# A change to a kernel

A Trainium2 kernel in Tile. Each change is traced through the code before it is run; then its result is given, and at the end why.

## The inputs

The reference program's inputs, by name, type and shape:

~~~text
x: float32 [2, 64, 64, 256]
L0_conv_mh_in_proj_w: float32 [1024, 256]
L0_conv_mh_conv_w: float32 [512, 4]
L0_conv_mh_conv_b: float32 [512]
L0_conv_mh_x_proj_w: float32 [48, 512]
L0_conv_mh_dt_w: float32 [512, 16]
L0_conv_mh_dt_b: float32 [512]
L0_conv_mh_A_log: float32 [512, 16]
L0_conv_mh_D: float32 [512]
L0_conv_mh_out_w: float32 [256, 512]
L0_conv_mv_in_proj_w: float32 [1024, 256]
L0_conv_mv_conv_w: float32 [512, 4]
L0_conv_mv_conv_b: float32 [512]
L0_conv_mv_x_proj_w: float32 [48, 512]
L0_conv_mv_dt_w: float32 [512, 16]
L0_conv_mv_dt_b: float32 [512]
L0_conv_mv_A_log: float32 [512, 16]
L0_conv_mv_D: float32 [512]
L0_conv_mv_out_w: float32 [256, 512]
L0_conv_fc_w: float32 [256, 1024]
L0_conv_fc_b: float32 [256]
L1_conv_t_norm_w: float32 [2, 256]
L1_conv_t_Win: float32 [2, 256, 1160]
L1_conv_t_Wconv: float32 [2, 640, 4]
L1_conv_t_bconv: float32 [2, 640]
L1_conv_t_dt_bias: float32 [2, 8]
L1_conv_t_A_log: float32 [2, 8]
L1_conv_t_D: float32 [2, 8]
L1_conv_t_gn_w: float32 [2, 512]
L1_conv_t_Wout: float32 [2, 512, 256]
L1_conv_b_norm_w: float32 [2, 256]
L1_conv_b_Win: float32 [2, 256, 1160]
L1_conv_b_Wconv: float32 [2, 640, 4]
L1_conv_b_bconv: float32 [2, 640]
L1_conv_b_dt_bias: float32 [2, 8]
L1_conv_b_A_log: float32 [2, 8]
L1_conv_b_D: float32 [2, 8]
L1_conv_b_gn_w: float32 [2, 512]
L1_conv_b_Wout: float32 [2, 512, 256]
~~~

## The kernel

This version passes the check below. Parts that the changes do not touch are left out, as marked.

~~~python
from contextlib import ExitStack
import concourse.bass as bass
import concourse.tile as tile
from concourse import mybir
from concourse.masks import make_identity
from concourse._compat import with_exitstack
F32 = mybir.dt.float32
AF = mybir.ActivationFunctionType
ALU = mybir.AluOpType
PSUM = bass.MemoryType.PSUM
P = 128
C = 256
KT = C // P
L = 64
NTOK = L * L
DI = 512
CT = DI // P
NS0 = 16
RANK = 16
NX = RANK + 2 * NS0
TAPS = 4
NH = 8
NS1 = 64
PROJ = 2 * DI + 2 * NS1 + NH
SB = 4
TB = SB * L
NBLK = NTOK // TB
V = 2 * TB
NPAIR = SB // 2
LOG_EXP = "natural_log_exp_and_others"
G8 = 8
BG = 2
def seq_view(t, axis, i):
    if axis == "h":
        return t[:, :, i * TB : (i + 1) * TB].rearrange("p k (s l) -> p k s l", l=L)
    return t.rearrange("p k (h w) -> p k w h", w=L)[:, :, i * SB : (i + 1) * SB, :]
def seqs(ap):
    return ap.rearrange("p (s l) -> p s l", l=L)
class Consts:
    def __init__(self, nc, pool):
        def tile_(shape, name):
            return pool.tile(shape, F32, name=name, tag=name)
        self.ident = tile_([P, P], "ident")
        make_identity(nc, self.ident)
        self.eps_gn = tile_([P, 1], "eps_gn")
        nc.gpsimd.memset(self.eps_gn, 1e-5)
        self.eps_rms = tile_([P, 1], "eps_rms")
        nc.gpsimd.memset(self.eps_rms, 1e-6)
        self.one = tile_([P, 1], "one")
        nc.gpsimd.memset(self.one, 1.0)
        self.mean_c = tile_([P, P], "mean_c")
        nc.gpsimd.memset(self.mean_c, 1.0 / C)
        self.mean_di = tile_([P, P], "mean_di")
        nc.gpsimd.memset(self.mean_di, 1.0 / DI)
        self.gavg = tile_([P, P], "gavg")
        nc.gpsimd.memset(self.gavg, 1.0 / G8)
        for base, mult, step in ((0, 1, -G8), (G8 - 1, -1, G8)):
            nc.gpsimd.affine_select(
                out=self.gavg,
                in_=self.gavg,
# ... lines 61 to 63 left out
                pattern=[[step, P // G8], [0, G8]],
                channel_multiplier=mult,
            )
        self.after = tile_([P, P], "after")
        self.before = tile_([P, P], "before")
        for t, mult in ((self.after, 1), (self.before, -1)):
            nc.gpsimd.memset(t, 1.0)
            nc.gpsimd.affine_select(
                out=t,
                in_=t,
                compare_op=ALU.is_gt,
                fill=0.0,
                base=0,
                pattern=[[-mult, P]],
                channel_multiplier=mult,
            )
        nc.gpsimd.memset(self.after[L:P, 0:L], 0.0)
        nc.gpsimd.memset(self.before[0:L, L:P], 0.0)
        self.upto = tile_([P, L], "upto")
        self.from_ = tile_([P, L], "from_")
        self.twice = tile_([P, L], "twice")
        for t, mult in ((self.upto, -1), (self.from_, 1)):
            nc.gpsimd.memset(t, 1.0)
            for q in range(2):
                rows = t[q * L : (q + 1) * L, :]
                nc.gpsimd.affine_select(
                    out=rows,
                    in_=rows,
                    compare_op=ALU.is_ge,
                    fill=0.0,
                    base=0,
                    pattern=[[-mult, L]],
                    channel_multiplier=mult,
                )
        for q in range(2):
            rows = slice(q * L, (q + 1) * L)
            nc.vector.tensor_scalar(
                self.twice[rows, :], self.ident[rows, rows], 1.0, None, ALU.add
            )
def group_norm(nc, k, pool, psum, src):
    n = NTOK // 512
    stats = pool.tile([P, KT, n, 6], F32, name="gn_stats")
    moments = pool.tile([P, KT, 2], F32, name="gn_moments")
    for kt in range(KT):
        for j in range(n):
            nc.vector.bn_stats(stats[:, kt, j, :], src[:, kt, j * 512 : (j + 1) * 512])
        nc.vector.bn_aggr(moments[:, kt, :], stats[:, kt, :, :].rearrange("p n s -> p (n s)"))
    mean = pool.tile([P, KT], F32, name="gn_mean")
    nc.vector.tensor_copy(mean, moments[:, :, 0])
    pm = psum.tile([P, 512], F32, name="ps_mm")
    nc.tensor.matmul(pm[:, 0:KT], lhsT=k.gavg, rhs=mean, start=True, stop=True)
    gmean = pool.tile([P, KT], F32, name="gn_gmean")
    nc.vector.tensor_copy(gmean, pm[:, 0:KT])
    spread = pool.tile([P, KT], F32, name="gn_spread")
    nc.vector.tensor_sub(spread, mean, gmean)
    nc.vector.tensor_mul(spread, spread, spread)
    nc.vector.tensor_add(spread, spread, moments[:, :, 1])
    pv = psum.tile([P, 512], F32, name="ps_mm")
    nc.tensor.matmul(pv[:, 0:KT], lhsT=k.gavg, rhs=spread, start=True, stop=True)
    std = pool.tile([P, KT], F32, name="gn_std")
    nc.scalar.activation(std, pv[:, 0:KT], AF.Sqrt, bias=k.eps_gn)
    scale = pool.tile([P, KT], F32, name="gn_scale")
    nc.vector.reciprocal(scale, std)
    shift = pool.tile([P, KT], F32, name="gn_shift")
    nc.vector.scalar_tensor_tensor(shift, gmean, -1.0, scale, ALU.mult, ALU.mult)
    return scale, shift
def layer0(tc, k, d, X, Y):
    nc = tc.nc
    with ExitStack() as ctx:
        small = ctx.enter_context(tc.tile_pool(name="l0_small", bufs=2))
        wp = ctx.enter_context(tc.tile_pool(name="l0_w", bufs=1))
        one = ctx.enter_context(tc.tile_pool(name="l0_one", bufs=1))
        two = ctx.enter_context(tc.tile_pool(name="l0_two", bufs=2))
        bcp = ctx.enter_context(tc.tile_pool(name="l0_bc", bufs=8))
        dram = ctx.enter_context(tc.tile_pool(name="l0_dram", bufs=3, space=bass.MemoryType.DRAM))
        ps_h = ctx.enter_context(tc.tile_pool(name="l0_ps_h", bufs=2, space=PSUM))
        ps_y = ctx.enter_context(tc.tile_pool(name="l0_ps_y", bufs=1, space=PSUM))
        ps_mm = ctx.enter_context(tc.tile_pool(name="l0_ps_mm", bufs=2, space=PSUM))
        def act(*args, **kwargs):
            tc.keep_in_program_order(nc.scalar.activation(*args, **kwargs))
        gscale, gshift = group_norm(nc, k, small, ps_mm, X)
        zeros = one.tile([P, CT * SB], F32, name="zeros")
        nc.vector.memset(zeros, 0.0)
        for axis, m, part in (("h", "mh", 2), ("v", "mv", 0)):
            w_in = wp.tile([P, KT, 2 * DI], F32, name="w_in")
            nc.sync.dma_start(out=w_in, in_=d[m + "_in_w"])
            w_x = wp.tile([P, CT, NX], F32, name="w_x")
            nc.sync.dma_start(out=w_x, in_=d[m + "_x_w"])
            w_dt = wp.tile([RANK, DI], F32, name="w_dt")
            nc.sync.dma_start(out=w_dt, in_=d[m + "_dt_w"])
            cols = wp.tile([P, CT, TAPS + 3 + NS0], F32, name="cols")
            nc.sync.dma_start(out=cols, in_=d[m + "_cols"])
            fcb = wp.tile([P, KT], F32, name="fcb")
            nc.sync.dma_start(out=fcb, in_=d["fc_b"])
            conv_w, conv_b = cols[:, :, 0:TAPS], cols[:, :, TAPS : TAPS + 1]
            dt_b, skip = cols[:, :, TAPS + 1 : TAPS + 2], cols[:, :, TAPS + 2 : TAPS + 3]
            neg_a = wp.tile([P, CT, NS0], F32, name="neg_a")
            act(neg_a, cols[:, :, TAPS + 3 :], AF.Exp)
            nc.vector.tensor_scalar(neg_a, neg_a, -1.0, None, ALU.mult)
            diag_w = wp.tile([P, CT, TAPS, P], F32, name="diag_w")
            diag_d = wp.tile([P, CT, P], F32, name="diag_d")
            for c in range(CT):
                for j in range(TAPS):
                    nc.gpsimd.tensor_scalar(
                        diag_w[:, c, j, :], k.ident, conv_w[:, c, j : j + 1], None, ALU.mult
                    )
                nc.gpsimd.tensor_scalar(diag_d[:, c, :], k.ident, skip[:, c, :], None, ALU.mult)
            out_w = two.tile([P, KT, DI], F32, name="prod")
            nc.sync.dma_start(out=out_w, in_=d[m + "_out_w"])
            fc_w = two.tile([P, 2, KT, C], F32, name="prod")
            nc.sync.dma_start(out=fc_w, in_=d["fc_w"][:, part : part + 2, :, :])
            w_out = wp.tile([P, CT, 2, C], F32, name="w_out")
            for c in range(CT):
                pw = ps_mm.tile([P, 512], F32, name="ps_mm")
                for j in range(2):
                    for kt in range(KT):
                        nc.tensor.matmul(
                            pw[:, j * C : (j + 1) * C],
                            lhsT=out_w[:, kt, c * P : (c + 1) * P],
# ... lines 183 to 185 left out
                        )
                act(w_out[:, c, :, :].rearrange("p j n -> p (j n)"), pw, AF.Copy)
            def project(i, blk):
                xs = seq_view(X, axis, i)
                xn = one.tile([P, KT, TB], F32, name="xn")
                for kt in range(KT):
                    nc.gpsimd.tensor_scalar(
                        seqs(xn[:, kt, :]),
                        xs[:, kt, :, :],
                        gscale[:, kt : kt + 1],
                        gshift[:, kt : kt + 1],
                        ALU.mult,
                        ALU.add,
                    )
                blk["xi"] = one.tile([P, CT, TB], F32, name="xi")
                blk["gate"] = two.tile([P, CT, TB], F32, name="gate")
                for pair in range(CT):
                    pp = ps_mm.tile([P, 512], F32, name="ps_mm")
                    for j in range(2):
                        mt = 2 * pair + j
                        for kt in range(KT):
                            nc.tensor.matmul(
                                pp[:, j * TB : (j + 1) * TB],
                                lhsT=w_in[:, kt, mt * P : (mt + 1) * P],
                                rhs=xn[:, kt, :],
                                start=kt == 0,
                                stop=kt == KT - 1,
                            )
                    yield
                    half = slice(2 * (pair % 2), 2 * (pair % 2) + 2)
                    dst = blk["xi" if pair < CT // 2 else "gate"]
                    act(dst[:, half, :].rearrange("p c t -> p (c t)"), pp, AF.Copy)
            def front(i, dr, blk, st):
                if dr == 0:
                    yield from project(i, blk)
                xi = blk["xi"]
                xc = two.tile([P, CT, TB], F32, name="xc")
                for c0 in range(0, CT, 2):
                    pc = ps_mm.tile([P, 512], F32, name="ps_mm")
                    for c in (c0, c0 + 1):
                        ps = pc[:, (c - c0) * TB : (c - c0 + 1) * TB]
                        pss, xis = seqs(ps), seqs(xi[:, c, :])
                        nc.tensor.matmul(
                            ps,
                            lhsT=diag_w[:, c, TAPS - 1, :],
                            rhs=xi[:, c, :],
                            start=True,
                            stop=False,
                        )
                        for j in range(1, TAPS):
                            to, of = slice(j, L), slice(0, L - j)
                            if dr:
                                to, of = of, to
                            nc.tensor.matmul(
                                pss[:, :, to],
                                lhsT=diag_w[:, c, TAPS - 1 - j, :],
                                rhs=xis[:, :, of],
                                start=False,
                                stop=j == TAPS - 1,
                            )
                    yield
                    for c in (c0, c0 + 1):
                        pss = seqs(pc[:, (c - c0) * TB : (c - c0 + 1) * TB])
                        act(
                            seqs(xc[:, c, :]),
                            pss[:, :, ::-1] if dr else pss,
                            AF.Identity,
                            bias=conv_b[:, c, :],
                        )
                act(xc, xc, AF.Silu)
                if dr == 0:
                    act(blk["gate"], blk["gate"], AF.Silu)
                tc.keep_in_program_order(nc.scalar.preload_act_table_set(LOG_EXP))
                px = ps_mm.tile([P, 512], F32, name="ps_mm")
                for c in range(CT):
                    nc.tensor.matmul(
                        px[:NX, :TB],
                        lhsT=w_x[:, c, :],
                        rhs=xc[:, c, :],
                        start=c == 0,
                        stop=c == CT - 1,
                    )
                yield
                dbc = two.tile([NX, TB], F32, name="dbc")
                act(dbc, px[:NX, :TB], AF.Copy)
                rows = dram.tile([1, 2, NS0, TB], F32, name="bc_rows")
                nc.sync.dma_start(
                    out=rows.rearrange("o k n t -> (o k n) t"), in_=dbc[RANK:NX, :]
                )
                groups = []
                for g in range(NS0 // BG):
                    bc = bcp.tile([P, 2, BG, TB], F32, name="bc")
                    nc.sync.dma_start(
                        out=bc,
                        in_=rows[:, :, g * BG : (g + 1) * BG, :].to_broadcast([P, 2, BG, TB]),
                    )
                    groups.append(bc)
                dt = two.tile([P, CT, TB], F32, name="dt")
                dtx = two.tile([P, CT, TB], F32, name="dtx")
                for c0 in range(0, CT, 2):
                    pd = ps_mm.tile([P, 512], F32, name="ps_mm")
                    for c in (c0, c0 + 1):
                        nc.tensor.matmul(
                            pd[:, (c - c0) * TB : (c - c0 + 1) * TB],
                            lhsT=w_dt[:, c * P : (c + 1) * P],
                            rhs=dbc[:RANK, :],
                            start=True,
                            stop=True,
                        )
                    yield
                    for c in (c0, c0 + 1):
                        ps = pd[:, (c - c0) * TB : (c - c0 + 1) * TB]
                        act(dtx[:, c, :], ps, AF.Abs, bias=dt_b[:, c, :])
                        act(dt[:, c, :], ps, AF.Relu, bias=dt_b[:, c, :])
                act(dtx, dtx, AF.Exp, scale=-1.0)
                act(dtx, dtx, AF.Ln, bias=k.one)
                nc.gpsimd.tensor_add(dt, dt, dtx)
                nc.gpsimd.tensor_mul(dtx, dt, xc)
                st.update(xc=xc, gate=blk["gate"], dt=dt, dtx=dtx, groups=groups)
            def prepare(st, n):
                h = ps_h.tile([P, CT, TB], F32, name="ps_h")
                hs = h.rearrange("p c (s l) -> p c s l", l=L)
                dts = st["dt"].rearrange("p c (s l) -> p c s l", l=L)
                for c in range(CT):
                    act(
                        hs[:, c, :, 1:],
                        dts[:, c, :, 1:],
                        AF.Exp,
                        scale=neg_a[:, c, n : n + 1],
                    )
                act(hs[:, :, :, 0], zeros.rearrange("p (c s) -> p c s", s=SB), AF.Copy)
                b = two.tile([P, CT, TB], F32, name="b")
                b_n = st["groups"][n // BG][:, 0, n % BG, :]
                nc.gpsimd.tensor_mul(b, st["dtx"], b_n.unsqueeze(1).to_broadcast([P, CT, TB]))
                return h, b
            def gated(st, dr, y):
                yg = two.tile([P, CT, TB], F32, name="yg")
                ys = y.rearrange("p c (s l) -> p c s l", l=L)
                nc.vector.tensor_mul(
                    yg.rearrange("p c (s l) -> p c s l", l=L),
                    ys[:, :, :, ::-1] if dr else ys,
                    st["gate"].rearrange("p c (s l) -> p c s l", l=L),
                )
                return yg
            def back(i, ygs):
                po = ps_mm.tile([P, 512], F32, name="ps_mm")
                for o in range(KT):
                    for c in range(CT):
                        for j in range(2):
                            nc.tensor.matmul(
                                po[:, o * TB : (o + 1) * TB],
                                lhsT=w_out[:, c, j, o * P : (o + 1) * P],
                                rhs=ygs[j][:, c, :],
                                start=c == 0 and j == 0,
                                stop=c == CT - 1 and j == 1,
                            )
                pos = po.rearrange("p (o s l) -> p o s l", o=KT, l=L)
                xs, out = seq_view(X, axis, i), seq_view(Y, axis, i)
                for o in range(KT):
                    if axis == "h":
                        nc.vector.scalar_tensor_tensor(
                            out[:, o], pos[:, o], fcb[:, o : o + 1], xs[:, o], ALU.add, ALU.add
                        )
                    else:
                        nc.vector.tensor_add(out[:, o], pos[:, o], out[:, o])
            units = [(i, dr) for i in range(NBLK) for dr in range(2)]
            blk, st, ygs = {}, {}, []
            for _ in front(0, 0, blk, st):
                pass
            ready = prepare(st, 0)
            finish = lambda: None
            for u, (i, dr) in enumerate(units):
                following = {}
                ahead = iter(())
                if u + 1 < len(units):
                    if units[u + 1][1] == 0:
                        blk = {}
                    ahead = front(*units[u + 1], blk, following)
                y = None
                for n in range(NS0):
                    h, b = ready
                    if n + 1 < NS0:
                        ready = prepare(st, n + 1)
                    else:
                        for _ in ahead:
                            pass
                        if following:
                            ready = prepare(following, 0)
                    hf = h.rearrange("p c t -> p (c t)")
                    nc.vector.tensor_tensor_scan(
                        hf, hf, b.rearrange("p c t -> p (c t)"), 0.0, ALU.mult, ALU.add
                    )
                    prod = two.tile([P, CT, TB], F32, name="prod")
                    c_n = st["groups"][n // BG][:, 1, n % BG, :]
                    nc.vector.tensor_mul(prod, h, c_n.unsqueeze(1).to_broadcast([P, CT, TB]))
                    if n == 0:
                        finish()
                        y = ps_y.tile([P, CT, TB], F32, name="ps_y")
                        for c in range(CT):
                            nc.tensor.matmul(
                                y[:, c, :],
                                lhsT=diag_d[:, c, :],
                                rhs=st["xc"][:, c, :],
                                start=c % 2 == 0,
                                stop=False,
                            )
                    for c in range(0, CT, 2):
                        nc.tensor.matmul(
                            y[:, c : c + 2, :],
                            lhsT=k.ident,
                            rhs=prod[:, c : c + 2, :],
                            start=False,
                            stop=n == NS0 - 1,
                        )
                    next(ahead, None)
                def finish(st=st, y=y, i=i, dr=dr):
                    ygs.append(gated(st, dr, y))
                    if dr:
                        back(i, ygs)
                        ygs.clear()
                st = following
            finish()
def layer1(tc, k, d, U, Y, out):
    nc = tc.nc
    with ExitStack() as ctx:
        small = ctx.enter_context(tc.tile_pool(name="l1_small", bufs=2))
        wp = ctx.enter_context(tc.tile_pool(name="l1_w", bufs=2))
        two = ctx.enter_context(tc.tile_pool(name="l1_two", bufs=2))
        ps_mm = ctx.enter_context(tc.tile_pool(name="l1_ps_mm", bufs=2, space=PSUM))
        ps_seg = ctx.enter_context(tc.tile_pool(name="l1_ps_seg", bufs=2, space=PSUM))
        ps_tr = ctx.enter_context(tc.tile_pool(name="l1_ps_tr", bufs=1, space=PSUM))
        ps_g = ctx.enter_context(tc.tile_pool(name="l1_ps_g", bufs=1, space=PSUM))
        ps_y = ctx.enter_context(tc.tile_pool(name="l1_ps_y", bufs=1, space=PSUM))
        def act(*args, **kwargs):
            tc.keep_in_program_order(nc.scalar.activation(*args, **kwargs))
        gscale, gshift = group_norm(nc, k, small, ps_mm, Y)
        for j in range(NTOK // 512):
            for kt in range(KT):
                t = slice(j * 512, (j + 1) * 512)
                nc.vector.tensor_scalar(
                    U[:, kt, t],
                    Y[:, kt, t],
                    gscale[:, kt : kt + 1],
                    gshift[:, kt : kt + 1],
                    ALU.mult,
                    ALU.add,
                )
        for call in range(4):
            ax, li = "tb"[call % 2], call // 2
            axis = "vh"[call % 2]
            w_in = wp.tile([P, KT, PROJ], F32, name="w_in")
            nc.sync.dma_start(out=w_in, in_=d[ax + "_Win"][li])
            w_out = wp.tile([P, CT, C], F32, name="w_out")
            nc.sync.dma_start(out=w_out, in_=d[ax + "_Wout"][li])
            norm_w = wp.tile([P, KT], F32, name="norm_w")
            nc.sync.dma_start(out=norm_w, in_=d[ax + "_norm_w"][li])
            cols = wp.tile([P, CT, TAPS + 3], F32, name="cols")
            nc.sync.dma_start(out=cols, in_=d[ax + "_cols"][li])
            bc_cols = wp.tile([NS1, 2, TAPS + 1], F32, name="bc_cols")
            nc.sync.dma_start(out=bc_cols, in_=d[ax + "_bc_cols"][li])
            heads = wp.tile([P, 2, NH], F32, name="heads")
            nc.sync.dma_start(out=heads, in_=d[ax + "_heads"][li : li + 1].to_broadcast([P, 2, NH]))
            for kt in range(KT):
                nc.vector.tensor_scalar(
                    w_in[:, kt, :], w_in[:, kt, :], norm_w[:, kt : kt + 1], None, ALU.mult
                )
            diag_d = wp.tile([P, CT, P], F32, name="diag_d")
            for c in range(CT):
                nc.vector.tensor_scalar(
                    w_out[:, c, :], w_out[:, c, :], cols[:, c, TAPS + 2 : TAPS + 3], None, ALU.mult
                )
                nc.gpsimd.tensor_scalar(
                    diag_d[:, c, :], k.ident, cols[:, c, TAPS + 1 : TAPS + 2], None, ALU.mult
                )
            neg_a = wp.tile([P, NH], F32, name="neg_a")
            tc.keep_in_program_order(nc.scalar.preload_act_table_set(LOG_EXP))
            act(neg_a, heads[:, 1, :], AF.Exp)
            nc.vector.tensor_scalar(neg_a, neg_a, -1.0, None, ALU.mult)
            def head(i, st):
                us = seq_view(U, axis, i)
                sq = two.tile([P, KT, TB], F32, name="sq")
                act(sq.rearrange("p k (s l) -> p k s l", l=L), us, AF.Square)
                rms = root_mean(sq, k.mean_c)
                xn = two.tile([P, KT, TB], F32, name="xn")
# ... lines 470 to 472 left out
                conv = two.tile([P, CT, TB], F32, name="conv")
                conv_bc = two.tile([NS1, 2, TB], F32, name="conv_bc")
                for pair in range(CT // 2):
                    yield
                    pp = ps_mm.tile([P, 512], F32, name="ps_mm")
# ... lines 478 to 482 left out
                pp = ps_mm.tile([P, 512], F32, name="ps_mm")
# ... lines 484 to 487 left out
                st.update(conv=conv, conv_bc=conv_bc)
            def project(ps, xn, col, width):
                for kt in range(KT):
                    nc.tensor.matmul(
                        ps,
                        lhsT=w_in[:, kt, col : col + width],
                        rhs=xn[:, kt, :],
                        start=kt == 0,
                        stop=kt == KT - 1,
                    )
            def causal_conv(dst, ps, w):
                dsts, pss = seqs(dst), seqs(ps)
                nc.vector.tensor_scalar(
# ... lines 501 to 511 left out
            def root_mean(sq, mean):
                n = sq.shape[1]
                pm = ps_mm.tile([P, 512], F32, name="ps_mm")
                for c in range(n):
                    nc.tensor.matmul(
                        pm[:, :TB], lhsT=mean, rhs=sq[:, c, :], start=c == 0, stop=c == n - 1
                    )
                rms = two.tile([P, TB], F32, name="rms")
                act(rms, pm[:, :TB], AF.Ln, bias=k.eps_rms)
                act(rms, rms, AF.Exp, scale=-0.5)
                return rms
            def middle(st):
                xn = st["xn"]
                xh = two.tile([P, CT, TB], F32, name="xh")
                act(xh, st["conv"], AF.Silu)
                bc = two.tile([NS1, 2, TB], F32, name="bc")
                act(bc, st["conv_bc"], AF.Silu)
                gate = two.tile([P, CT, TB], F32, name="gate")
                for pair in range(CT // 2):
                    pp = ps_mm.tile([P, 512], F32, name="ps_mm")
# ... lines 532 to 536 left out
                pdt = ps_g.tile([P, 512], F32, name="ps_g")
# ... lines 538 to 546 left out
                dt = two.tile([P, NPAIR, NH], F32, name="dt")
                tmp = two.tile([P, NPAIR, NH], F32, name="tmp")
                dta = two.tile([P, NPAIR, NH], F32, name="dta")
# ... lines 550 to 560 left out
            def mix_of(st, q):
                xh, bc = st["xh"], st["bc"]
                pt = ps_tr.tile([P, DI], F32, name="ps_tr")
# ... lines 564 to 567 left out
                xdt = two.tile([P, NH, DI // NH], F32, name="xdt")
# ... lines 569 to 573 left out
                pg = ps_g.tile([P, 512], F32, name="ps_g")
# ... lines 575 to 583 left out
                scores = two.tile([P, L], F32, name="scores")
                nc.vector.tensor_mul(scores, pg[:, :L], k.twice)
                dta_q = st["dta"][:, q, :].unsqueeze(2).to_broadcast([P, NH, L])
                pseg = ps_seg.tile([P, NH, L], F32, name="ps_seg")
                for n, (inner, outer) in enumerate(((k.upto, k.after), (k.from_, k.before))):
                    terms = two.tile([P, NH, L], F32, name=f"terms{n}", tag=f"terms{n}")
                    nc.gpsimd.tensor_mul(terms, dta_q, inner.unsqueeze(1).to_broadcast([P, NH, L]))
                    nc.tensor.matmul(pseg, lhsT=outer, rhs=terms, start=n == 0, stop=n == 1)
                mix = two.tile([P, NH, L], F32, name="mix")
# ... lines 593 to 595 left out
            def tail(i, st):
# ... lines 597 to 600 left out
                yg = two.tile([P, CT, TB], F32, name="yg")
# ... lines 602 to 604 left out
                for e in range(2):
                    py = ps_y.tile([P, CT, NPAIR, L], F32, name=f"ps_y{e}", tag=f"ps_y{e}")
# ... lines 607 to 626 left out
                sq = two.tile([P, CT, TB], F32, name="sq2")
                act(sq, yg, AF.Square)
                po = ps_mm.tile([P, 512], F32, name="ps_mm")
# ... lines 630 to 639 left out
                res = two.tile([P, KT, TB], F32, name="res")
# ... lines 641 to 668 left out
def mamba_layers_kernel(ctx: ExitStack, tc: tile.TileContext, d: dict, out: bass.AP):
    nc = tc.nc
    cpool = ctx.enter_context(tc.tile_pool(name="consts", bufs=1))
    big = ctx.enter_context(tc.tile_pool(name="big", bufs=1))
    k = Consts(nc, cpool)
    d0 = {n[3:]: a for n, a in d.items() if n.startswith("L0_")}
    d1 = {n[3:]: a for n, a in d.items() if n.startswith("L1_")}
    for b in range(out.shape[0]):
        X = big.tile([P, KT, NTOK], F32, name="XU")
        for j in range(NTOK // 512):
            t = slice(j * 512, (j + 1) * 512)
            nc.sync.dma_start(out=X[:, :, t], in_=d["x"][b][:, :, t])
        Y = big.tile([P, KT, NTOK], F32, name="Y")
        layer0(tc, k, d0, X, Y)
        U = big.tile([P, KT, NTOK], F32, name="XU")
        layer1(tc, k, d1, U, Y, out[b])
def _layout(inputs):
    import numpy as np
    a = {n: np.asarray(v) for n, v in inputs.items()}
    def parts(w):
        return np.moveaxis(w.reshape(-1, P, *w.shape[1:]), 0, 1)
    x = a["x"]
# ... lines 691 to 715 left out
def kernel(**inputs):
# ... lines 717 to 722 left out
    arrays, args = {}, {}
    for name, a in _layout(inputs).items():
        arrays[f"in_{name}_dram"] = a
        args[name] = nc.dram_tensor(
# ... lines 727 to 729 left out
    out = nc.dram_tensor("out_dram", (n_img, P, KT, NTOK), F32, kind="ExternalOutput").ap()
# ... lines 731 to 736 left out
~~~

## The check

Each version is built for the chip and then run in the instruction-level simulator with its race detector on. The run must end, and the outputs must be finite and agree with the reference within bounds. A version can fail by a data race, a semaphore race, a deadlock, NaN or inf, wrong values, a read of memory that it has not written, or a refusal by the build. The simulator fills memory that was never written with NaN and refuses most reads of bytes that still belong to an earlier tile. Tile gives a tile its slot at its first write; tiles of one tag take their slots in the order in which the code first writes them, while other ready work may be reordered; a deadlock over slots is found when the kernel is built.

## Change 1, to the kernel above

~~~diff
--- before.py
+++ after.py
@@ -29,6 +29,7 @@
 NPAIR = SB // 2
 LOG_EXP = "natural_log_exp_and_others"
 G8 = 8
+AHEAD = 2
 BG = 2
 def seq_view(t, axis, i):
     if axis == "h":
@@ -134,13 +135,17 @@
         wp = ctx.enter_context(tc.tile_pool(name="l0_w", bufs=1))
         one = ctx.enter_context(tc.tile_pool(name="l0_one", bufs=1))
         two = ctx.enter_context(tc.tile_pool(name="l0_two", bufs=2))
+        three = ctx.enter_context(tc.tile_pool(name="l0_three", bufs=3))
         bcp = ctx.enter_context(tc.tile_pool(name="l0_bc", bufs=8))
         dram = ctx.enter_context(tc.tile_pool(name="l0_dram", bufs=3, space=bass.MemoryType.DRAM))
         ps_h = ctx.enter_context(tc.tile_pool(name="l0_ps_h", bufs=2, space=PSUM))
         ps_y = ctx.enter_context(tc.tile_pool(name="l0_ps_y", bufs=1, space=PSUM))
         ps_mm = ctx.enter_context(tc.tile_pool(name="l0_ps_mm", bufs=2, space=PSUM))
+        pin = tc.keep_in_program_order
         def act(*args, **kwargs):
-            tc.keep_in_program_order(nc.scalar.activation(*args, **kwargs))
+            pin(nc.scalar.activation(*args, **kwargs))
+        def matmul(out, lhsT, rhs, start, stop):
+            pin(nc.tensor.matmul(out, lhsT=lhsT, rhs=rhs, start=start, stop=stop))
         gscale, gshift = group_norm(nc, k, small, ps_mm, X)
         zeros = one.tile([P, CT * SB], F32, name="zeros")
         nc.vector.memset(zeros, 0.0)
@@ -189,13 +194,15 @@
                 xs = seq_view(X, axis, i)
                 xn = one.tile([P, KT, TB], F32, name="xn")
                 for kt in range(KT):
-                    nc.gpsimd.tensor_scalar(
-                        seqs(xn[:, kt, :]),
-                        xs[:, kt, :, :],
-                        gscale[:, kt : kt + 1],
-                        gshift[:, kt : kt + 1],
-                        ALU.mult,
-                        ALU.add,
+                    pin(
+                        nc.gpsimd.tensor_scalar(
+                            seqs(xn[:, kt, :]),
+                            xs[:, kt, :, :],
+                            gscale[:, kt : kt + 1],
+                            gshift[:, kt : kt + 1],
+                            ALU.mult,
+                            ALU.add,
+                        )
                     )
                 blk["xi"] = one.tile([P, CT, TB], F32, name="xi")
                 blk["gate"] = two.tile([P, CT, TB], F32, name="gate")
@@ -204,67 +211,55 @@
                     for j in range(2):
                         mt = 2 * pair + j
                         for kt in range(KT):
-                            nc.tensor.matmul(
+                            matmul(
                                 pp[:, j * TB : (j + 1) * TB],
-                                lhsT=w_in[:, kt, mt * P : (mt + 1) * P],
-                                rhs=xn[:, kt, :],
-                                start=kt == 0,
-                                stop=kt == KT - 1,
+                                w_in[:, kt, mt * P : (mt + 1) * P],
+                                xn[:, kt, :],
+                                kt == 0,
+                                kt == KT - 1,
                             )
                     yield
                     half = slice(2 * (pair % 2), 2 * (pair % 2) + 2)
                     dst = blk["xi" if pair < CT // 2 else "gate"]
                     act(dst[:, half, :].rearrange("p c t -> p (c t)"), pp, AF.Copy)
-            def front(i, dr, blk, st):
-                if dr == 0:
-                    yield from project(i, blk)
+            def front(dr, blk, st):
                 xi = blk["xi"]
                 xc = two.tile([P, CT, TB], F32, name="xc")
-                for c0 in range(0, CT, 2):
-                    pc = ps_mm.tile([P, 512], F32, name="ps_mm")
-                    for c in (c0, c0 + 1):
-                        ps = pc[:, (c - c0) * TB : (c - c0 + 1) * TB]
-                        pss, xis = seqs(ps), seqs(xi[:, c, :])
-                        nc.tensor.matmul(
-                            ps,
-                            lhsT=diag_w[:, c, TAPS - 1, :],
-                            rhs=xi[:, c, :],
-                            start=True,
-                            stop=False,
+                for c in range(CT):
+                    if c % 2 == 0:
+                        pc = ps_mm.tile([P, 512], F32, name="ps_mm")
+                    ps = pc[:, c % 2 * TB : (c % 2 + 1) * TB]
+                    pss, xis = seqs(ps), seqs(xi[:, c, :])
+                    matmul(ps, diag_w[:, c, TAPS - 1, :], xi[:, c, :], True, False)
+                    for j in range(1, TAPS):
+                        to, of = slice(j, L), slice(0, L - j)
+                        if dr:
+                            to, of = of, to
+                        matmul(
+                            pss[:, :, to],
+                            diag_w[:, c, TAPS - 1 - j, :],
+                            xis[:, :, of],
+                            False,
+                            j == TAPS - 1,
                         )
-                        for j in range(1, TAPS):
-                            to, of = slice(j, L), slice(0, L - j)
-                            if dr:
-                                to, of = of, to
-                            nc.tensor.matmul(
-                                pss[:, :, to],
-                                lhsT=diag_w[:, c, TAPS - 1 - j, :],
-                                rhs=xis[:, :, of],
-                                start=False,
-                                stop=j == TAPS - 1,
+                    yield
+                    if c % 2:
+                        for e in (c - 1, c):
+                            pss = seqs(pc[:, e % 2 * TB : (e % 2 + 1) * TB])
+                            act(
+                                seqs(xc[:, e, :]),
+                                pss[:, :, ::-1] if dr else pss,
+                                AF.Identity,
+                                bias=conv_b[:, e, :],
                             )
-                    yield
-                    for c in (c0, c0 + 1):
-                        pss = seqs(pc[:, (c - c0) * TB : (c - c0 + 1) * TB])
-                        act(
-                            seqs(xc[:, c, :]),
-                            pss[:, :, ::-1] if dr else pss,
-                            AF.Identity,
-                            bias=conv_b[:, c, :],
-                        )
                 act(xc, xc, AF.Silu)
                 if dr == 0:
                     act(blk["gate"], blk["gate"], AF.Silu)
                 tc.keep_in_program_order(nc.scalar.preload_act_table_set(LOG_EXP))
+                yield
                 px = ps_mm.tile([P, 512], F32, name="ps_mm")
                 for c in range(CT):
-                    nc.tensor.matmul(
-                        px[:NX, :TB],
-                        lhsT=w_x[:, c, :],
-                        rhs=xc[:, c, :],
-                        start=c == 0,
-                        stop=c == CT - 1,
-                    )
+                    matmul(px[:NX, :TB], w_x[:, c, :], xc[:, c, :], c == 0, c == CT - 1)
                 yield
                 dbc = two.tile([NX, TB], F32, name="dbc")
                 act(dbc, px[:NX, :TB], AF.Copy)
@@ -280,29 +275,34 @@
                         in_=rows[:, :, g * BG : (g + 1) * BG, :].to_broadcast([P, 2, BG, TB]),
                     )
                     groups.append(bc)
+                yield
                 dt = two.tile([P, CT, TB], F32, name="dt")
                 dtx = two.tile([P, CT, TB], F32, name="dtx")
-                for c0 in range(0, CT, 2):
-                    pd = ps_mm.tile([P, 512], F32, name="ps_mm")
-                    for c in (c0, c0 + 1):
-                        nc.tensor.matmul(
-                            pd[:, (c - c0) * TB : (c - c0 + 1) * TB],
-                            lhsT=w_dt[:, c * P : (c + 1) * P],
-                            rhs=dbc[:RANK, :],
-                            start=True,
-                            stop=True,
-                        )
-                    yield
-                    for c in (c0, c0 + 1):
-                        ps = pd[:, (c - c0) * TB : (c - c0 + 1) * TB]
-                        act(dtx[:, c, :], ps, AF.Abs, bias=dt_b[:, c, :])
-                        act(dt[:, c, :], ps, AF.Relu, bias=dt_b[:, c, :])
+                pds = []
+                for c in range(CT):
+                    if c % 2 == 0:
+                        pds.append(ps_mm.tile([P, 512], F32, name="ps_mm"))
+                    matmul(
+                        pds[-1][:, c % 2 * TB : (c % 2 + 1) * TB],
+                        w_dt[:, c * P : (c + 1) * P],
+                        dbc[:RANK, :],
+                        True,
+                        True,
+                    )
+                yield
+                for c in range(CT):
+                    ps = pds[c // 2][:, c % 2 * TB : (c % 2 + 1) * TB]
+                    act(dtx[:, c, :], ps, AF.Abs, bias=dt_b[:, c, :])
+                    act(dt[:, c, :], ps, AF.Relu, bias=dt_b[:, c, :])
+                    if c == 1:
+                        yield
+                yield
                 act(dtx, dtx, AF.Exp, scale=-1.0)
                 act(dtx, dtx, AF.Ln, bias=k.one)
-                nc.gpsimd.tensor_add(dt, dt, dtx)
-                nc.gpsimd.tensor_mul(dtx, dt, xc)
+                pin(nc.gpsimd.tensor_add(dt, dt, dtx))
+                pin(nc.gpsimd.tensor_mul(dtx, dt, xc))
                 st.update(xc=xc, gate=blk["gate"], dt=dt, dtx=dtx, groups=groups)
-            def prepare(st, n):
+            def decay(st, n):
                 h = ps_h.tile([P, CT, TB], F32, name="ps_h")
                 hs = h.rearrange("p c (s l) -> p c s l", l=L)
                 dts = st["dt"].rearrange("p c (s l) -> p c s l", l=L)
@@ -314,17 +314,23 @@
                         scale=neg_a[:, c, n : n + 1],
                     )
                 act(hs[:, :, :, 0], zeros.rearrange("p (c s) -> p c s", s=SB), AF.Copy)
-                b = two.tile([P, CT, TB], F32, name="b")
-                b_n = st["groups"][n // BG][:, 0, n % BG, :]
-                nc.gpsimd.tensor_mul(b, st["dtx"], b_n.unsqueeze(1).to_broadcast([P, CT, TB]))
-                return h, b
+                return h
+            def spread_of(st, what, n):
+                rows = st["groups"][n // BG][:, what, n % BG, :]
+                return rows.unsqueeze(1).to_broadcast([P, CT, TB])
+            def inflow(st, n):
+                b = three.tile([P, CT, TB], F32, name="b")
+                pin(nc.gpsimd.tensor_mul(b, st["dtx"], spread_of(st, 0, n)))
+                return b
             def gated(st, dr, y):
                 yg = two.tile([P, CT, TB], F32, name="yg")
                 ys = y.rearrange("p c (s l) -> p c s l", l=L)
-                nc.vector.tensor_mul(
-                    yg.rearrange("p c (s l) -> p c s l", l=L),
-                    ys[:, :, :, ::-1] if dr else ys,
-                    st["gate"].rearrange("p c (s l) -> p c s l", l=L),
+                pin(
+                    nc.vector.tensor_mul(
+                        yg.rearrange("p c (s l) -> p c s l", l=L),
+                        ys[:, :, :, ::-1] if dr else ys,
+                        st["gate"].rearrange("p c (s l) -> p c s l", l=L),
+                    )
                 )
                 return yg
             def back(i, ygs):
@@ -332,79 +338,90 @@
                 for o in range(KT):
                     for c in range(CT):
                         for j in range(2):
-                            nc.tensor.matmul(
+                            matmul(
                                 po[:, o * TB : (o + 1) * TB],
-                                lhsT=w_out[:, c, j, o * P : (o + 1) * P],
-                                rhs=ygs[j][:, c, :],
-                                start=c == 0 and j == 0,
-                                stop=c == CT - 1 and j == 1,
+                                w_out[:, c, j, o * P : (o + 1) * P],
+                                ygs[j][:, c, :],
+                                c == 0 and j == 0,
+                                c == CT - 1 and j == 1,
                             )
+                        if c % 2:
+                            yield
                 pos = po.rearrange("p (o s l) -> p o s l", o=KT, l=L)
                 xs, out = seq_view(X, axis, i), seq_view(Y, axis, i)
                 for o in range(KT):
                     if axis == "h":
-                        nc.vector.scalar_tensor_tensor(
-                            out[:, o], pos[:, o], fcb[:, o : o + 1], xs[:, o], ALU.add, ALU.add
+                        pin(
+                            nc.vector.scalar_tensor_tensor(
+                                out[:, o], pos[:, o], fcb[:, o : o + 1], xs[:, o], ALU.add, ALU.add
+                            )
                         )
                     else:
-                        nc.vector.tensor_add(out[:, o], pos[:, o], out[:, o])
+                        pin(nc.vector.tensor_add(out[:, o], pos[:, o], out[:, o]))
+            def beside(i, dr, blk, ygs, following):
+                if dr == 0:
+                    yield
+                    if i:
+                        yield from back(i - 1, ygs)
+                    else:
+                        for _ in range(CT):
+                            yield
+                    yield from front(1, blk, following)
+                elif i + 1 < NBLK:
+                    yield from project(i + 1, blk)
+                    yield from front(0, blk, following)
             units = [(i, dr) for i in range(NBLK) for dr in range(2)]
-            blk, st, ygs = {}, {}, []
-            for _ in front(0, 0, blk, st):
+            blk, st = {}, {}
+            for piece in (project(0, blk), front(0, blk, st)):
+                for _ in piece:
+                    pass
+            h = decay(st, 0)
+            bs = [inflow(st, n) for n in range(AHEAD)]
+            ygs, finish = [], None
+            for i, dr in units:
+                following = {}
+                pieces = beside(i, dr, blk, ygs, following)
+                y = ps_y.tile([P, CT, TB], F32, name="ps_y")
+                for n in range(NS0):
+                    if n + AHEAD == NS0:
+                        for _ in pieces:
+                            pass
+                    if n + 1 < NS0:
+                        h_next = decay(st, n + 1)
+                    elif following:
+                        h_next = decay(following, 0)
+                    if n + AHEAD < NS0:
+                        bs.append(inflow(st, n + AHEAD))
+                    elif following:
+                        bs.append(inflow(following, n + AHEAD - NS0))
+                    hf = h.rearrange("p c t -> p (c t)")
+                    b = bs.pop(0).rearrange("p c t -> p (c t)")
+                    pin(nc.vector.tensor_tensor_scan(hf, hf, b, 0.0, ALU.mult, ALU.add))
+                    prod = three.tile([P, CT, TB], F32, name="prod")
+                    pin(nc.vector.tensor_mul(prod, h, spread_of(st, 1, n)))
+                    if n == 0 and finish:
+                        ygs.append(finish())
+                    next(pieces, None)
+                    for c in range(0, CT, 2):
+                        matmul(
+                            y[:, c : c + 2, :],
+                            k.ident,
+                            prod[:, c : c + 2, :],
+                            n == 0,
+                            n == NS0 - 1,
+                        )
+                    if n == 1:
+                        for c in range(CT):
+                            matmul(y[:, c, :], diag_d[:, c, :], st["xc"][:, c, :], False, False)
+                    h = h_next
+                def finish(st=st, y=y, dr=dr):
+                    if dr == 0:
+                        ygs.clear()
+                    return gated(st, dr, y)
+                st = following
+            ygs.append(finish())
+            for _ in back(NBLK - 1, ygs):
                 pass
-            ready = prepare(st, 0)
-            finish = lambda: None
-            for u, (i, dr) in enumerate(units):
-                following = {}
-                ahead = iter(())
-                if u + 1 < len(units):
-                    if units[u + 1][1] == 0:
-                        blk = {}
-                    ahead = front(*units[u + 1], blk, following)
-                y = None
-                for n in range(NS0):
-                    h, b = ready
-                    if n + 1 < NS0:
-                        ready = prepare(st, n + 1)
-                    else:
-                        for _ in ahead:
-                            pass
-                        if following:
-                            ready = prepare(following, 0)
-                    hf = h.rearrange("p c t -> p (c t)")
-                    nc.vector.tensor_tensor_scan(
-                        hf, hf, b.rearrange("p c t -> p (c t)"), 0.0, ALU.mult, ALU.add
-                    )
-                    prod = two.tile([P, CT, TB], F32, name="prod")
-                    c_n = st["groups"][n // BG][:, 1, n % BG, :]
-                    nc.vector.tensor_mul(prod, h, c_n.unsqueeze(1).to_broadcast([P, CT, TB]))
-                    if n == 0:
-                        finish()
-                        y = ps_y.tile([P, CT, TB], F32, name="ps_y")
-                        for c in range(CT):
-                            nc.tensor.matmul(
-                                y[:, c, :],
-                                lhsT=diag_d[:, c, :],
-                                rhs=st["xc"][:, c, :],
-                                start=c % 2 == 0,
-                                stop=False,
-                            )
-                    for c in range(0, CT, 2):
-                        nc.tensor.matmul(
-                            y[:, c : c + 2, :],
-                            lhsT=k.ident,
-                            rhs=prod[:, c : c + 2, :],
-                            start=False,
-                            stop=n == NS0 - 1,
-                        )
-                    next(ahead, None)
-                def finish(st=st, y=y, i=i, dr=dr):
-                    ygs.append(gated(st, dr, y))
-                    if dr:
-                        back(i, ygs)
-                        ygs.clear()
-                st = following
-            finish()
 def layer1(tc, k, d, U, Y, out):
     nc = tc.nc
     with ExitStack() as ctx:
~~~

### Trace

1. The hunks, in order.
   - `AHEAD = 2` is new.
   - Pool `l0_three` (bufs=3) is added to layer 0, with `pin` and a pinned `matmul` helper.
   - `project`: its GpSimd scalings and matmuls are pinned.
   - `front` loses `i` and the call to `project`. It yields per conv chunk, after the table preload, after the row loads and around the dt matmuls. `pds` holds two `ps_mm` tiles.
   - `prepare` is split into `decay` (tag `ps_h`) and `inflow` (tag `b`, now in `three`).
   - `back` is a generator, and `beside` orders `back`, `project` and `front`.
   - The main loop takes `prod` from `three`, starts y with the identity matmul at n=0, and adds the `diag_d` matmuls at n=1.

2. PSUM banks. `ps_h` has 4096 B per tile, so 2 banks times 2 slots is 4. `ps_y` takes 2 and `ps_mm` takes 2. The total is 8 of 8, unchanged.

3. Does y still accumulate correctly? At n=0, c=0 and c=2 each write `y[:, c : c + 2, :]`, 512 fp32 columns or one whole bank, with start `n == 0`. Every bit of that bank is cleared and set again by the same matmul. At n=1 the diag matmuls use `False, False` and add onto set bits, as do n=1..15 of the identity matmul. The Trainium skill's PSUM page says that a matmul without the first flag adds where the bit is set. The sum is prod(0..15) + D·xc, the same terms as before.

4. Does the first y write come after the old y is read? `ps_y` has one slot. At n=0 of a unit the code emits scan 0, prod 0, then `finish()`, which is `gated` on the old y, and only then the matmuls. The old y's last matmuls need prod 15, already emitted on VectorE. No circle forms.

5. Generator counts. `front` yields 4 (conv) + 1 (after the preload) + 1 (px) + 1 (rows) + 1 (pds) + 1 (at c==1) + 1 = 10. `beside` with dr=0 gives 1 + 4 + 10 = 15, since `back` yields for o in 0,1 at c=1,3. With dr=1 it gives 4 + 10 = 14. `next(pieces, None)` runs for n=0..13, and n=14 drains the rest before `inflow(following, 0)`. `following` is therefore filled by then, and `decay(following, 0)` at n=15 finds `dt`.

6. The `bs` list. It starts with b0 and b1. At n=0 it gains b2 and pops b0; at n=7 it gains b9 and pops b7; at n=13 it gains b15; at n=14 and n=15 it gains the next unit's b0 and b1. At most three are live, matching bufs=3. In the last unit `following` is empty, nothing is appended, and b14 and b15 are popped. `h_next` is stale at the very end but no scan uses it.

7. Does `back` see the right pair? In unit (1,0), n=0 appends the gated result of (0,1) to the list holding (0,0)'s. The first `next` only reaches the bare `yield`. At n=1 `back(0, ygs)` starts with two entries, and it ends by n=5. Unit (1,1), n=0 clears the list and appends (1,0)'s. After unit (15,1) the last append makes the pair, and `back(NBLK - 1, ygs)` is run out. At i=0, dr=0, `finish` is None and four bare yields stand in.

8. `ps_mm` slots. Each pp or pc is evacuated by `act` before the next but one is requested. px is evacuated into `dbc` before `pds` takes both slots, and no other `ps_mm` request falls between the `pds` matmuls and their Abs/Relu reads. `po` in `back` is read by VectorE before `front` goes on to its second tile. No slot waits for itself.

9. Could the eight `bc` slots deadlock? The next unit's group g needs the slot of the current group g. Group 7's last reader is prod at n=15, emitted after the drain at n=14. At n=14 and n=15 the code needs only `following["groups"][0]`, whose slot is free after prod at n=1. The sync DMA of group 7 has no later DMA that those steps need. It closes.

10. Other tiles. `xi` has one slot: `project(i + 1)` runs in unit (i,1), after conv for (i,1) ended in unit (i,0). `st["gate"]` keeps its own tile while `blk["gate"]` is replaced, and `gate` has two slots. `xc` is last read at n=1 of its unit, with two slots. The operand kinds stay legal: GpSimd has only SBUF operands, and VectorE takes one PSUM input in `gated` and in the scan.

11. SBUF space. `b` leaves `two` (-8192 B), and `three` adds b and prod, 2 × 3 × 4096 = 24576 B. Does `prod` leave `two`? No: `out_w = two.tile([P, KT, DI], F32, name="prod")` and `fc_w = two.tile(... name="prod")` still stand, each 4096 B, so that tag keeps 8192 B. The growth is 16384 B. Bytes per partition, small tiles padded to 32 B:
   - consts: 6×512 + 3×256 + 3×32 = 3936.
   - big: XU 32768 + Y 32768 = 65536.
   - `l0_small`: (384 + 32 + 6×32) × 2 = 1216.
   - `l0_w`: w_in 8192, w_x 768, w_dt 2048, cols 384, fcb 32, neg_a 256, diag_w 8192, diag_d 2048, w_out 8192 = 30112.
   - `l0_one`: zeros 64 + xn 2048 + xi 4096 = 6208.
   - `l0_two`: prod, gate, xc, dt, dtx, yg at 4096 each, dbc 1024 = 25600, × 2 = 51200.
   - `l0_three`: 24576.
   - `l0_bc`: 2×2×256×4 = 4096, × 8 = 32768.
   
   Sum: 3936 + 65536 = 69472; 70688; 100800; 107008; 158208; 182784; 215552.

12. The limit. The Trainium skill's SBUF page gives 224 KiB active less 16 KiB of descriptor scratch, about 208 KiB: 229376 − 16384 = 212992 B. The total exceeds it by 2560 B. Without padding it is 3852 + 65536 + 896 + 30072 + 6208 + 51200 + 24576 + 32768 = 215108, still more than 2,000 B over. The version before stood at 199168 B, which fits. All these pools are open together in layer 0, so nothing in the printed lines lets them share space. The `kernel` lines that create the core object are left out, so a smaller scratch setting there cannot be seen.

13. Weighing. Schedule, flags, lists and slots all close. The one fault found is space: the weights' `prod` tag stays behind in `two` while the loop's `prod` gets three more slots, and the layer 0 pools pass the usable partition size. It is met while building, before any simulation. The forecast is a build refusal for lack of SBUF, with the unseen scratch setting as the remaining doubt.

Verdict before the run: the build refuses it (chance of passing: 22 in 100).

### Result

The version was refused by the build.

~~~text
ValueError: Not enough space for pool "l0_bc" with 32 kb per partition, max_allocated=0 in MemoryType.SB. There was 29.34375 kb per partition left
  Pool allocated at kernel.py:139
  line 749, in kernel: mamba_layers_kernel(tc, args, out)
~~~

## Trying a fix

Step 11 found this fault, and step 12 forecast the refusal. The message's `l0_bc` needs 32 kb and had 29.34375 kb left, so 2720 B are missing, near the trace's 2560 B. `out_w` and `fc_w` keep a second `prod` tag in `two`. The repair gives all `prod` tiles one home, as before.

~~~diff
--- before.py
+++ after.py
@@ -174,7 +174,7 @@
                     )
                 nc.gpsimd.tensor_scalar(diag_d[:, c, :], k.ident, skip[:, c, :], None, ALU.mult)
-            out_w = two.tile([P, KT, DI], F32, name="prod")
+            out_w = three.tile([P, KT, DI], F32, name="prod")
             nc.sync.dma_start(out=out_w, in_=d[m + "_out_w"])
-            fc_w = two.tile([P, 2, KT, C], F32, name="prod")
+            fc_w = three.tile([P, 2, KT, C], F32, name="prod")
             nc.sync.dma_start(out=fc_w, in_=d["fc_w"][:, part : part + 2, :, :])
             w_out = wp.tile([P, CT, 2, C], F32, name="w_out")
~~~

Both weight tiles hold 4096 B, the size of the loop's `prod`, so sharing its three slots removes 8192 B from `two`. That leaves 38240 B for the 32768 B of `l0_bc`, 5472 B spare. For the second axis `out_w` and `fc_w` wait for earlier `prod` tiles, whose matmuls are already emitted, so no circle forms. The remaining risk is a fault in the new pinned schedule, which the build had not yet reached. Chance of passing: 88 in 100.

The patched version passed the check.

The run confirms that space was the only obstacle: the pinned schedule, with `prod` shared in `three`, also passes, though not run on a chip. The patch cures the fault and keeps the whole change. It gives up only separate slots for `out_w` and `fc_w`, which now take turns with the loop's tiles. One reference in the try is off: "step 12 forecast the refusal"; step 12 adds up the excess and step 13 makes the forecast.

## Why change 1 failed

The rule, which the message applies, is that pools open together must fit in one partition. A tag's slots belong to its pool, and if any tile of that pool uses the tag they stay reserved there for as long as the pool is open. Before the change `l0_three` did not exist, and the weights and the loop shared the two `prod` slots in `two`, so eight `bc` slots fitted.

On a chip. The build refuses this version, so no program exists and nothing reaches a chip.

The trace in hindsight. The forecast was right, and steps 11 and 12 decided it. Step 12 says "exceeds it by 2560 B", where the message gives 32 − 29.34375 KiB, which is 2720 B. The listed terms of step 11 recount correctly; neither the printed code nor the message shows whether the other 160 B lie in the pools or in the limit. The yields of step 5 (10, 15 and 14) and the list trips of step 6 also recount correctly. The refusal settles step 12's doubt about the left-out lines of `kernel`: no smaller scratch setting made enough room. The refused version never ran, so steps 3 to 10 were first put to the test by the patched version, which keeps the same order and passed.

To carry over. When a change adds a pool, a tag or buffers, add up in bytes every SBUF pool open at the same time and compare with the roughly 208 KiB usable in a partition. When it moves a tag to another pool, check first whether another tile still uses that tag in the old pool, because its slots then count in both.
